# A change to a kernel

A Trainium2 kernel in raw Bass. Each change is traced through the code before it is run; then its result is given, and at the end why.

## The inputs

From the reference program:

~~~python
kernel_name = 'mk_metaformer_d2_conv_nhwc768_r2_f59fe3'
~~~

The reference program's inputs, by name, type and shape:

~~~text
x: float32 [1, 32, 32, 384]
L0_conv_qkv_w: float32 [1152, 384]
L0_conv_qkv_b: float32 [1152]
L0_conv_proj_w: float32 [384, 384]
L0_conv_proj_b: float32 [384]
L0_ffn_gate_w: float32 [8, 384]
L0_ffn_gate_b: float32 [8]
L0_ffn_w_fc: float32 [8, 1536, 384]
L0_ffn_b_fc: float32 [8, 1536]
L0_ffn_w_proj: float32 [8, 384, 1536]
L0_ffn_b_proj: float32 [8, 384]
L1_conv_wq: float32 [384, 384]
L1_conv_bq: float32 [384]
L1_conv_wk: float32 [384, 384]
L1_conv_bk: float32 [384]
L1_conv_wv: float32 [384, 384]
L1_conv_bv: float32 [384]
L1_conv_wo: float32 [384, 384]
L1_conv_bo: float32 [384]
L1_conv_attn_biases: float32 [12, 2]
L1_conv_ln1_g: float32 [384]
L1_conv_ln1_b: float32 [384]
L1_conv_ln3_g: float32 [384]
L1_conv_ln3_b: float32 [384]
L1_conv_w1: float32 [384, 1536]
L1_conv_b1: float32 [1536]
L1_conv_w2: float32 [1536, 384]
L1_conv_b2: float32 [384]
L1_ffn_gate_w: float32 [384, 6]
L1_ffn_gate_b: float32 [6]
L1_ffn_w1: float32 [6, 384, 1536]
L1_ffn_b1: float32 [6, 1536]
L1_ffn_w2: float32 [6, 1536, 384]
L1_ffn_b2: float32 [6, 384]
~~~

## The kernel

This version passes the check below. Parts that the changes do not touch are left out, as marked.

~~~python
from contextlib import ExitStack
from itertools import groupby
import numpy as np
import concourse.bass as bass
from concourse import mybir
F32 = mybir.dt.float32
F32R = mybir.dt.float32r
BF16 = mybir.dt.bfloat16
U32 = mybir.dt.uint32
I32 = mybir.dt.int32
ALU = mybir.AluOpType
ACT = mybir.ActivationFunctionType
AX = mybir.AxisListType
P = 128
T = 1024
C = 384
META = 4
W = C + META
F = 1536
NT = T // P
NC_ = C // P
NF = F // P
H = 12
D = C // H
HPC = P // D
SCALE = float(D) ** -0.5
HALF = 512
NH = T // HALF
S = 32
V = P // S
ROPE = 8
E0, E1 = 8, 6
EM = 8
TOP = 2
WIDE = 384
NB = WIDE // P
RANK_N = ((320, 256, 320, 320, 256, 256, 256, 256), (384, 256, 384, 384, 320, 320))
NARROW = 256
TILES = EM + TOP * T // NARROW
MOST = T // NARROW
ROWS = TILES + MOST + 2
REGION = T + NARROW
SLOTS = -(-(EM * REGION + WIDE) // T) * T
HALVES = 2
TH = NT // HALVES
QT = T // NARROW
H_RING = 3
HELD = 4 * C
STEPS = 9
QUARTER = 256
NQ = T // QUARTER
HEADS = (0, 4, 8, 1, 2, 3, 5, 6, 7, 9, 10, 11)
DONE_AT = (5, 8, 11)
POOL_HEADS = 2
ROW_DMAS = 4 * (HPC - 1) - (POOL_HEADS - 1)
GROUP = 4
NG = NF // GROUP
ROW_MAX = 96
XN_RING = 4
P_RING = 4
PAIR_RING = 2
PART = T // HPC
EVACS = 2 * HPC
PAIRS = H * NT // 2 - 1
LEAD = 13
NEG = 2
def build(nc, a, out):
    with ExitStack() as ctx:
        program(nc, a, out, ctx)
def maxima_order():
    order = []
    for h in range(H):
        for t in range(NT):
            order.append(("tile", h, t))
            if h and t == NEG - 1:
                order.append(("turn", h - 1, 0))
    order.append(("turn", H - 1, 0))
    return order
def maxima_at(u):
    return 1 + (u % NT == 0)
def alone_from():
    done, u = LEAD, 0
    while done < len(maxima_order()):
        done += maxima_at(u)
        u += 1
    return u
ALONE_FROM = alone_from()
def scores_at(u):
    return 0 if u >= ALONE_FROM and (u - ALONE_FROM) % 2 else 4
def program(nc, a, out, ctx):
    def sb(name, shape, dt=F32, where=ctx):
        return where.enter_context(nc.sbuf_tensor(name, shape, dt))
    def sem(name):
        return ctx.enter_context(nc.semaphore(name))
    grouped = [nc.dram_tensor(f"grouped{n}", (SLOTS, W), F32, kind="Internal").ap() for n in range(2)]
    residual = [nc.dram_tensor("residual0", (T + P, C), F32, kind="Internal").ap(), out]
    LN_PE = {0: 0, 1: NT, 3: 2 * NT, 4: 3 * NT, 5: 4 * NT}
    BY_HALVES = (1, 4, 5)
    ROOTS = {k: sum(2 if j in BY_HALVES else 1 for j in range(k)) for k in range(6)}
    XN = {0: 0, 1: NT, 3: 2 * NT, 4: 3 * NT, 5: 4 * NT}
# ... lines 101 to 117 left out
    def h_tile(f, n_own):
        at = f % (HELD // n_own) * n_own
        return held[:, at:at + n_own]
    ident = sb("ident", [P, P])
    bn_raw = sb("bn_raw", [P, NT, 6])
    bn_mv = sb("bn_mv", [P, NT, 2])
# ... lines 124 to 139 left out
    nothing = sb("nothing", [P, NB, META])
# ... lines 141 to 166 left out
    with ExitStack() as ff:
# ... lines 168 to 211 left out
        top_f = sb("top_f", [P, NT, 2], F32, ff)
        gates = sb("gates", [P, 4, NT], F32, ff)
        comb = sb("comb", [P, NT, 8], F32, ff)
        comb2 = sb("comb2", [P, NT, 8], F32, ff)
        combT = sb("combT", [8, T], F32, ff)
    y_tile = x_res
    bank = ctx.enter_context(nc.psum_tensor("bank", [P, 8, HALF], F32))
    G = {}
    def named(name):
        if name not in G:
            G[name] = sem(name)
        return G[name]
    EACH = {"qk_mm": NT, "qk": NT, "qk_tr": NT, "hi": NT, "lo": NT, "v_mm": NT, "v": NT,
# ... lines 225 to 228 left out
    def since(n, name, value):
        return named(name), n * EACH[name] + value
# ... lines 231 to 234 left out
        def load(name, dst, src):
            sp.dma_start(dst, src).then_inc(named(name), 16)
            loads[name] = loads.get(name, 0) + 16
        def attention_weights(n, pre):
            load(f"{pre}w", w_qkv[:, :, :], a[f"{pre}qkv"].rearrange("(c p) n -> p c n", p=P))
            load(f"{pre}w", b_qkv[:, :], a[f"{pre}bqkv"].partition_broadcast(P))
            load(f"{pre}bias_o", b_o[:, :], a[f"{pre}bo"].partition_broadcast(P))
# ... lines 242 to 262 left out
        def weights(n, pre, index, w1_src, w2_src):
            if index:
                sp.wait_ge(named(f"{pre}w1_lo"), NG * index)
            sp.dma_start(w1[:, :, :], w1_src.rearrange("(c p) n -> p c n", p=P)).then_inc(named(f"{pre}w1_in"), 16)
            if index:
                sp.wait_ge(named(f"{pre}w2_lo"), NG * index)
            sp.dma_start(w2[:, :, :], w2_src.rearrange("(c p) n -> p c n", p=P)).then_inc(named(f"{pre}w2_in"), 16)
        def later_experts(n, pre, n_e):
            src1 = a[f"{pre}w1"].rearrange("e k n -> (e k) n")
            src2 = a[f"{pre}w2"].rearrange("e k n -> (e k) n")
            sp.wait_ge(named("plan"), n + 1)
            for r in range(1, n_e):
                lane = sp.value_load(plan[0:1, 3, r:r + 1], min_val=0, max_val=n_e - 1)
                weights(n, pre, n + r, src1[bass.ds(lane * C, C), :], src2[bass.ds(lane * F, F), :])
        def put_residual(n, pre):
            for half in range(NH):
                of_half = slice(half * NT // NH, (half + 1) * NT // NH)
                sp.wait_ge(named("b2_add"), NT * n + (half + 1) * NT // NH)
                sp.dma_start(residual[n][half * HALF:half * HALF + HALF, :].rearrange("(t p) c -> p t c", p=P),
                             x_res[:, of_half, :]).then_inc(named(f"{pre}put"), 16)
            sp.dma_start(residual[n][T:T + P, :], x_res[:, 0, :]).then_inc(named(f"{pre}put"), 16)
# ... lines 284 to 321 left out
    TABLES = 9
    CONST = 16 * 5
    FFC = [32, 64, 80]
# ... lines 325 to 327 left out
        def step(ins):
            n[0] += 1
            ins.then_inc(done, 1)
            pool.wait_ge(done, n[0])
# ... lines 332 to 363 left out
    def tables(pool):
# ... lines 365 to 371 left out
        pool.iota(tile_no[:, :], pattern=[[1, ROWS]], base=0, channel_multiplier=0,
                  allow_small_or_imprecise_dtypes=True).then_inc(done, 1)
        pool.memset(rows[:, :, :], 0.0).then_inc(done, 1)
        pool.memset(nothing[:, :, :], 0.0).then_inc(done, 1)
        pool.iota(nobody[:, :], pattern=[[0, 1]], base=T + 1, channel_multiplier=1,
                  allow_small_or_imprecise_dtypes=True).then_inc(done, 1)
        rank_tables(pool)
        pool.iota(lanes[:, :], pattern=[[1, EM]], base=0, channel_multiplier=0,
                  allow_small_or_imprecise_dtypes=True).then_inc(done, 1)
        pool.wait_ge(done, TABLES)
    def runs(of):
        start = 0
        for value, group in groupby(of + (of[-1],) * (EM - len(of))):
            n = len(list(group))
            yield value, slice(start, start + n)
            start += n
    def rank_tables(pool):
        done, n = named("ranked"), 0
        for k in range(2):
            pool.iota(ranked[:, k, 0, 1:EM], pattern=[[-1, EM - 1]], base=EM - 2, channel_multiplier=0,
                      allow_small_or_imprecise_dtypes=True).then_inc(done, 1)
            pool.memset(ranked[:, k, 0, 0:1], 2.0e6).then_inc(done, 1)
            n += 2
# ... lines 395 to 402 left out
    def clear(pool):
        for to in grouped:
            pool.dma_start(to[:, :].rearrange("(p i t) c -> p i (t c)", p=P, t=NT),
                           rows[:, :, :].rearrange("p t c -> p (t c)").unsqueeze(1).to_broadcast(
                               [P, SLOTS // T, NT * W])).then_inc(named("cleared"), 16)
    def exchange(pool, n, pre, n_e):
# ... lines 409 to 419 left out
        PUT = 16
# ... lines 421 to 483 left out
    def low_by_pool(pool, pre, index):
        for i in range(NG):
            own = slice(F // NG * i, F // NG * (i + 1))
            pool.wait_ge(named(f"{pre}w1_hi"), NG * index + i + 1)
            pool.tensor_tensor(w1_lo[:, :, own], w1[:, :, own], w1_hi[:, :, own].bitcast(F32),
                               ALU.subtract).then_inc(named(f"{pre}w1_lo"), 1)
    def middle_rows(pool, n):
        for t in range(NT):
            pool.wait_ge(*since(n, "hi", t + 1))
            for j in range(POOL_HEADS):
                ins = pool.tensor_copy(k_stack[D:2 * D, j:H:HPC, t * P:(t + 1) * P],
                                       stage[D * j:D * j + D, t // 2 % 2, 2, :,
                                             P * (t % 2):P * (t % 2) + P].bitcast(F32))
                ins.then_inc(named("pool_rows"), 1)
        pool.wait_ge(*since(n, "pool_rows", POOL_HEADS * NT))
    def sum_pairs(pool, n):
        for g in range(PAIRS):
            pool.wait_ge(*since(n, "exp", 2 * g + 2))
            if g >= PAIR_RING:
                pool.wait_ge(*since(n, "den_mm", g - PAIR_RING + 1))
            pool.tensor_tensor(pairs[:, g % PAIR_RING, :], probs[:, 2 * g % P_RING, :],
                               probs[:, (2 * g + 1) % P_RING, :], ALU.add).then_inc(named("pair"), 1)
    @block.gpsimd
    def _(pool):
        pool.memset(ident[:, :], 0.0).then_inc(named("id0"), 1)
        pool.wait_ge(named("id0"), 1)
        pool.affine_select(out=ident[:, :], in_=ident[:, :], compare_op=ALU.not_equal, fill=1.0, base=0,
                           pattern=[[-1, P]], channel_multiplier=1).then_inc(named("ident"), 1)
        pool.wait_ge(named("ident"), 1)
        tables(pool)
        for n, pre in enumerate(("l0", "l1")):
            if n:
                pool.wait_ge(named("all_out"), 1)
            pool.memset(k_stack[ROW_MAX:ROW_MAX + 1, :, :].bitcast(F32), 1.0).then_inc(named("ones"), 1)
            pool.wait_ge(named("ones"), 2 * n + 1)
            pool.memset(ones_v[:, :], 1.0).then_inc(named("ones"), 1)
            if n:
                variate_tables(pool)
                pool.wait_ge(named("bias_of"), H)
            pool.wait_ge(named("ones"), 2 * n + 2)
            middle_rows(pool, n)
            acc = flat if n else x_res
            pool.wait_ge(named(f"{pre}bias_o"), 16)
            pool.wait_ge(named("xn"), NT * (3 if n else 1))
            for t in range(NT):
                pool.tensor_tensor(acc[:, t, :], acc[:, t, :], b_o[:, :], ALU.add).then_inc(named("bo"), 1)
            if not n:
                clear(pool)
            sum_pairs(pool, n)
            pool.wait_ge(*since(n, "att", NC_ * NT))
            low_by_pool(pool, pre, 0)
            if n:
                for t in range(NT):
                    tok = slice(t * P, (t + 1) * P)
                    pool.wait_ge(named("xT"), LN_PE[4] + t + 1)
                    pool.tensor_copy(rows_hi[:, t, 0:C].rearrange("p (c q) -> p c q", c=NC_),
                                     xT[:, :, tok]).then_inc(named("xT_hi"), 1)
                low_by_pool(pool, pre, 1)
            else:
                pool.wait_ge(named("cleared"), 16 * 2)
                pool.iota(row_token, pattern=[[P, NT]], base=1, channel_multiplier=1,
                          allow_small_or_imprecise_dtypes=True).then_inc(named("row_token"), 1)
                pool.wait_ge(*since(n, "proj_add", NT))
                pool.memset(h_hi[:, :, NARROW:WIDE].bitcast(F32), 0.0).then_inc(named("h_zero"), 1)
                pool.memset(h_lo[:, :, NARROW:WIDE].bitcast(F32), 0.0).then_inc(named("h_zero"), 1)
                pool.wait_ge(named("row_token"), 1)
                pool.wait_ge(named("h_zero"), 2)
            exchange(pool, n, pre, E1 if n else E0)
    @block.vector
    def _(dve):
        chain = [0]
        def step(ins):
            chain[0] += 1
            ins.then_inc(named("dve_chain"), 1)
            dve.wait_ge(named("dve_chain"), chain[0])
        def stats(src, t):
            step(dve.bn_stats(bn_raw[:, t, :], src[:, t, :]))
            dve.bn_aggr(bn_mv[:, t, :], bn_raw[:, t, :]).then_inc(named("stats"), 1)
        def root(k, variance, eps, half=None):
            of = slice(0, NT) if half is None else slice(half * NT // 2, (half + 1) * NT // 2)
            dve.tensor_scalar(var_eps[:, of], variance[:, of], eps, None, ALU.add).then_inc(named("var"), 1)
            dve.wait_ge(named("std"), ROOTS[k] + (half or 0) + 1)
            step(dve.reciprocal(rstd0[:, of], std[:, of]))
            step(dve.tensor_tensor(newton[:, of], rstd0[:, of], rstd0[:, of], ALU.mult))
            step(dve.tensor_tensor(newton[:, of], newton[:, of], var_eps[:, of], ALU.mult))
            step(dve.tensor_scalar(newton[:, of], newton[:, of], -0.5, 1.5, ALU.mult, ALU.add))
            step(dve.tensor_tensor(rstd[:, of], newton[:, of], rstd0[:, of], ALU.mult))
# ... lines 571 to 586 left out
        def normalize(k, src, eps, dst=None, half=None):
            tiles_of = range(NT) if half is None else range(half * NT // 2, (half + 1) * NT // 2)
            dve.wait_ge(named("stats"), XN[k] + tiles_of.stop)
            root(k, bn_mv[:, :, 1], eps, half)
            for t in tiles_of:
                if k == 1 and t == 0:
                    dve.wait_ge(named("cleared"), 16 * 2)
                if dst is None and t >= XN_RING:
                    dve.wait_ge(named("ln_tr"), LN_PE[k] + t - XN_RING + 1)
                to = dst[:, t, :] if dst is not None else xn[:, t % XN_RING, :]
                dve.tensor_scalar(to, src[:, t, :], bn_mv[:, t, 0:1], rstd[:, t:t + 1],
                                  ALU.subtract, ALU.mult).then_inc(named("xn"), 1)
# ... lines 599 to 646 left out
        def attention(n, pre):
            order = maxima_order()
            at = [0]
            def maxima(count):
                for _ in range(count):
                    if at[0] == len(order):
                        return
                    kind, h, t = order[at[0]]
                    dve.wait_ge(*since(n, "mx_mm", at[0] + 1))
                    pair = 2 * (at[0] % 2)
                    if kind == "tile":
                        ins = dve.tensor_reduce(row_max[:, h, t:t + 1], bank[:, pair:pair + 2, :], AX.XY, ALU.max)
# ... lines 659 to 663 left out
                    else:
                        if h >= 2:
                            dve.wait_ge(named(f"{pre}shifted{h % 2}"), 16 * (h // 2))
                        dve.tensor_copy(shift[:, h % 2, :], bank[0:NT, pair, 0:P]).then_inc(named("shift"), 1)
                    at[0] += 1
            def divide(c, t):
                tok = slice(t * P, (t + 1) * P)
                step(dve.reciprocal(den[:, c, tok], den[:, c, tok]))
                dve.tensor_tensor(attT[:, c, tok], attT[:, c, tok], den[:, c, tok],
                                  ALU.mult).then_inc(named("att"), 1)
# ... lines 674 to 699 left out
        def gating(k, n_e, half):
# ... lines 701 to 716 left out
            dve.wait_ge(named("gate_top"), NT * k + of.stop)
            dve.tensor_tensor(gates[:, 0, of], top[:, of, 1], top[:, of, 0], ALU.subtract).then_inc(named("gap"), 1)
            step(dve.tensor_copy(top_f[:, of, :], top_i[:, of, 0:TOP]))
            wide = [P, TH, EM]
# ... lines 721 to 725 left out
        def slots(k, n_e, half):
# ... lines 727 to 738 left out
            dve.wait_ge(named("gap_exp"), HALVES * k + half + 1)
            step(dve.tensor_scalar(gates[:, 2, of], gates[:, 1, of], 1.0, None, ALU.add))
            step(dve.reciprocal(gates[:, 3, of], gates[:, 2, of]))
            step(dve.tensor_tensor(gates[:, 2, of], gates[:, 1, of], gates[:, 3, of], ALU.mult))
            dve.tensor_copy(row_second[:, of], gates[:, 2, of])
            dve.tensor_tensor(row_excess[:, of], gates[:, 3, of], gates[:, 2, of],
                              ALU.subtract).then_inc(named("slots"), 1)
        def planning(k, n_e):
# ... lines 747 to 786 left out
        def output_bias(k):
            for j, gate in ((0, 3), (1, 2)):
                to = comb if j else comb2
                step(dve.tensor_tensor(to[:, :, :], pick[:, j],
                                       gates[:, gate, :].unsqueeze(2).to_broadcast([P, NT, EM]), ALU.mult))
            dve.tensor_tensor(comb[:, :, :], comb[:, :, :], comb2[:, :, :], ALU.add).then_inc(named("comb"), 1)
            for t in range(NT):
# ... lines 794 to 800 left out
        def high_weights(pre, index):
            dve.wait_ge(named(f"{pre}w1_in"), 16 * index + 16)
            for i in range(NG):
                own = slice(F // NG * i, F // NG * (i + 1))
                dve.tensor_copy(w1_hi[:, :, own], w1[:, :, own]).then_inc(named(f"{pre}w1_hi"), 1)
                low_weights(pre, index, False, i)
        def low_weights(pre, index, second, only=None):
            for i in range(NG) if only is None else (only,):
                if second:
                    own = slice(GROUP * i, GROUP * i + GROUP)
                    dve.wait_ge(named(f"{pre}w2_hi"), NG * index + i + 1)
                    dve.tensor_tensor(w2_lo[:, own, :], w2[:, own, :], w2_hi[:, own, :].bitcast(F32),
                                      ALU.subtract).then_inc(named(f"{pre}w2_lo"), 1)
                else:
                    own = slice(F // NG * i, F // NG * (i + 1))
                    dve.wait_ge(named(f"{pre}w1_hi"), NG * index + i + 1)
                    dve.tensor_tensor(w1_lo[:, :, own], w1[:, :, own], w1_hi[:, :, own].bitcast(F32),
                                      ALU.subtract).then_inc(named(f"{pre}w1_lo"), 1)
        def experts(k, pre, n_e):
            def rows_low(g):
                for b in range(NB):
                    own = slice(b * P, b * P + P)
                    dve.wait_ge(named(f"{pre}x_hi"), NB * g + (b + 1))
                    dve.tensor_tensor(xt_lo[:, :, own], bank[:, 3 + b, 0:C].rearrange("p (c q) -> p c q", c=NC_),
                                      xt_hi[:, :, own].bitcast(F32), ALU.subtract).then_inc(named(f"{pre}x_lo"), 1)
            rows_low(0)
            low_weights(pre, k, True)
            dve.wait_ge(named("plan"), k + 1)
            for r in range(n_e):
                n_tiles = dve.value_load(plan[0:1, 0, r:r + 1], min_val=1, max_val=MOST)
                first = dve.value_load(plan[0:1, 1, r:r + 1], min_val=0, max_val=TILES)
                first_block = dve.value_load(plan[0:1, 2, r:r + 1], min_val=0, max_val=TILES * NB)
                with dve.Fori(0, n_tiles) as i:
                    rows_low(first + i + 1)
                if r + 1 < n_e:
                    high_weights(pre, k + r + 1)
                    for i in range(NG):
                        if i < NG - 1:
                            dve.wait_ge(named(f"{pre}w2_free{i}"), first + n_tiles)
                        else:
                            dve.wait_ge(named(f"{pre}y_mm"), first_block + n_tiles * -(-RANK_N[k][r] // P))
                        if i == 0:
                            dve.wait_ge(named(f"{pre}w2_in"), 16 * (k + r + 1) + 16)
                        own = slice(GROUP * i, GROUP * i + GROUP)
                        dve.tensor_copy(w2_hi[:, own, :], w2[:, own, :]).then_inc(named(f"{pre}w2_hi"), 1)
                        low_weights(pre, k + r + 1, True, i)
        def take_back():
            for t in range(NT):
                dve.wait_ge(named(f"x_back{t // 2}"), 16)
                stats(x_res, t)
        def mlp(normalize_half):
            for t in range(NT):
                tok = slice(t * P, (t + 1) * P)
                dve.wait_ge(named("xT_hi"), t + 1)
                dve.tensor_tensor(xT_lo[:, :, tok], xT[:, :, tok],
                                  rows_hi[:, t, 0:C].rearrange("p (c q) -> p c q", c=NC_).bitcast(F32),
                                  ALU.subtract).then_inc(named("xT_low"), 1)
            low_weights("l1", 0, True)
            for q in range(QT):
                for f in range(NF):
                    at = NF * q + f
                    dve.wait_ge(named("hT_hi"), at + 1)
                    dve.tensor_tensor(h_lo[:, f, 0:NARROW], h_tile(f, NARROW),
                                      h_hi[:, f, 0:NARROW].bitcast(F32), ALU.subtract).then_inc(named("hT_low"), 1)
# ... lines 865 to 868 left out
        def add_outputs(q):
            for t in range(NT // QT * q, NT // QT * (q + 1)):
                dve.wait_ge(named("ff_y"), t + 1)
                dve.tensor_tensor(x_res[:, t, :], x_res[:, t, :], bank[:, 6 + t % 2, 0:C],
                                  ALU.add).then_inc(named("ff_add"), 1)
                dve.wait_ge(named("ff_add"), t + 1)
                stats(x_res, t)
        def route(k, pre, n_e):
            for half in range(HALVES):
                gating(k, n_e, half)
                slots(k, n_e, half)
            planning(k, n_e)
            output_bias(k)
            experts(k, pre, n_e)
        dve.wait_ge(named("x_in"), 32)
        for t in range(NT):
# ... lines 885 to 894 left out
        project(1, "l1", flat, lambda half: normalize(4, flat, 1e-5, None, half))
        mlp(lambda half: normalize(5, x_res, 1e-5, flat, half))
        route(1, "l1", E1)
    @block.scalar
    def _(act):
        preloads = [0]
        def root(k, half=None):
            of = slice(0, NT) if half is None else slice(half * NT // 2, (half + 1) * NT // 2)
            act.wait_ge(named("var"), ROOTS[k] + (half or 0) + 1)
            act.activation(std[:, of], var_eps[:, of], ACT.Sqrt).then_inc(named("std"), 1)
        def to_xT(k, aff=None, between=None, then=None):
            if aff is not None:
                act.wait_ge(named("const"), CONST)
            if k in BY_HALVES:
                root(k, 0)
            if between is not None:
                between()
            for t in range(NT):
                if k in BY_HALVES and t == TH:
                    root(k, 1)
                    if then is not None:
                        preload(then)
                act.wait_ge(named("ln_tr"), LN_PE[k] + t + 1)
                tok = slice(t * P, (t + 1) * P)
                if aff is None:
                    ins = act.activation(xT[:, :, tok], bank[:, t % 4, 0:C].rearrange("p (c q) -> p c q", c=NC_),
                                         ACT.Copy)
                else:
                    for c in range(NC_):
                        ins = act.activation(xT[:, c, tok], bank[:, t % 4, c * P:(c + 1) * P], ACT.Identity,
                                             scale=affine[:, aff, 0, c:c + 1], bias=affine[:, aff, 1, c:c + 1])
                ins.then_inc(named("xT"), 1)
        def high_halves(n, pre):
            for t in range(NT):
                act.wait_ge(*since(n, "qk_tr", t + 1))
                if t % 2 == 0 and t >= 4:
                    act.wait_ge(named(f"{pre}first{t // 2 % 2}"), 16 * 3 * (t // 4))
                    act.wait_ge(named(f"{pre}stack{t // 2 % 2}"), 16 * ROW_DMAS * (t // 4))
                    act.wait_ge(*since(n, "act_rows", 2 * (t - 2)))
                    act.wait_ge(*since(n, "pool_rows", 2 * (t - 2)))
                for i in range(2):
                    ins = act.activation(stage[:, t // 2 % 2, 2 * i, :, P * (t % 2):P * (t % 2) + P],
                                         bank[:, 6 + i, 0:C].rearrange("p (c q) -> p c q", c=NC_), ACT.Copy)
                ins.then_inc(named("hi"), 1)
                act.wait_ge(*since(n, "hi", t + 1))
                for j in range(HPC):
                    for stack, kind in ((q_stack, 0), (k_stack, 2)):
                        ins = act.activation(stack[0:D, j:H:HPC, t * P:(t + 1) * P],
                                             stage[D * j:D * j + D, t // 2 % 2, kind, :,
                                                   P * (t % 2):P * (t % 2) + P].bitcast(F32), ACT.Copy)
                    if j in (0, HPC - 1):
                        ins.then_inc(named("act_rows"), 1)
        def softmax(n, pre):
            def keep(h, i):
                part, sums = divmod(i, 2)
                c, j = divmod(HEADS[h], HPC)
                to = den if sums else attT
                act.activation(to[D * j:D * j + D, c, part * PART:part * PART + PART],
                               bank[D * part:D * part + D, 6 + h % 2, sums * PART:sums * PART + PART],
                               ACT.Copy).then_inc(named("acc_copy"), 1)
            act.wait_ge(*since(n, "v_mm", NT))
            for u in range(H * NT):
                h, kt = divmod(u, NT)
                act.wait_ge(*since(n, "st", u + 1))
                if u >= P_RING:
                    act.wait_ge(*since(n, "pv", u - P_RING + 1))
                    act.wait_ge(*since(n, "pair", min((u - P_RING) // 2 + 1, PAIRS)))
                b = scores_at(u)
                act.activation(probs[:, u % P_RING, :], bank[:, b:b + 2, :].rearrange("p a b -> p (a b)"), ACT.Exp,
                               scale=SCALE).then_inc(named("exp"), 1)
                if h and 3 <= kt < 7:
                    act.wait_ge(*since(n, "pv", NT * h))
                    act.wait_ge(*since(n, "den_mm", NT // 2 * h))
                    keep(h - 1, 2 * (kt - 3))
                    keep(h - 1, 2 * (kt - 3) + 1)
            act.wait_ge(*since(n, "pv", NT * H))
            act.wait_ge(*since(n, "den_mm", PAIRS))
            for i in range(EVACS):
                keep(H - 1, i)
        def preload(func):
            act.activation(idle[:, :], ident[0:1, 0:1], func).then_inc(named("preload"), 1)
            preloads[0] += 1
            act.wait_ge(named("preload"), preloads[0])
        def high_weights(pre, index, second):
            for i in range(NG):
                if i == 0:
                    act.wait_ge(named(f"{pre}w2_in" if second else f"{pre}w1_in"), 16 * index + 16)
                if second:
                    own = slice(GROUP * i, GROUP * i + GROUP)
                    act.activation(w2_hi[:, own, :], w2[:, own, :], ACT.Copy).then_inc(named(f"{pre}w2_hi"), 1)
                else:
                    own = slice(F // NG * i, F // NG * (i + 1))
                    act.activation(w1_hi[:, :, own], w1[:, :, own], ACT.Copy).then_inc(named(f"{pre}w1_hi"), 1)
        def mlp_gelu():
            act.wait_ge(named("ffc"), FFC[1])
            for q in range(QT):
                for f in range(NF):
                    at = NF * q + f
                    act.wait_ge(named("ff_h"), at + 1)
                    if at >= HELD // NARROW:
                        act.wait_ge(named("hT_low"), at - HELD // NARROW + 1)
                    act.activation(h_tile(f, NARROW), bank[:, f % H_RING, 0:NARROW], ACT.Gelu,
                                   bias=b1[:, E0 + E1, f:f + 1]).then_inc(named("ff_g"), 1)
                    act.wait_ge(named("ff_g"), at + 1)
                    act.activation(h_hi[:, f, 0:NARROW], h_tile(f, NARROW),
                                   ACT.Copy).then_inc(named("hT_hi"), 1)
        def experts(k, pre, n_e, func, row):
            def rows_high(g):
                for b in range(NB):
                    own = slice(b * P, b * P + P)
                    act.wait_ge(named(f"{pre}x_tr"), NB * g + (b + 1))
                    act.activation(xt_hi[:, :, own], bank[:, 3 + b, 0:C].rearrange("p (c q) -> p c q", c=NC_),
                                   ACT.Copy).then_inc(named(f"{pre}x_hi"), 1)
            def gelus(g, n_own, lane):
                for f in range(NF):
                    act.wait_ge(named(f"{pre}h"), g * NF + (f + 1))
                    if f >= HELD // n_own:
                        act.wait_ge(named(f"{pre}h_lo"), g * NF + (f - HELD // n_own + 1))
                    act.activation(h_tile(f, n_own), bank[:, f % H_RING, 0:n_own], func,
                                   bias=b1[:, bass.ds(lane + row, 1), f]).then_inc(named(f"{pre}g"), 1)
                    act.wait_ge(named(f"{pre}g"), g * NF + (f + 1))
                    act.activation(h_hi[:, f, 0:n_own], h_tile(f, n_own),
                                   ACT.Copy).then_inc(named(f"{pre}h_hi"), 1)
            preload(func)
            rows_high(0)
            act.wait_ge(named("plan"), k + 1)
            for r in range(n_e):
                n_own = RANK_N[k][r]
                blocks = -(-n_own // P)
                n_tiles = act.value_load(plan[0:1, 0, r:r + 1], min_val=1, max_val=MOST)
                first = act.value_load(plan[0:1, 1, r:r + 1], min_val=0, max_val=TILES)
                first_block = act.value_load(plan[0:1, 2, r:r + 1], min_val=0, max_val=TILES * NB)
                lane = act.value_load(plan[0:1, 3, r:r + 1], min_val=0, max_val=n_e - 1)
                with act.Fori(0, n_tiles) as i:
                    g = first + i
                    gb = first_block + i * blocks
                    gelus(g, n_own, lane)
                    rows_high(g + 1)
                    act.wait_ge(named(f"{pre}whose"), STEPS * g + 7)
                    act.wait_ge(named(f"{pre}y_out"), gb * 16 + 16)
                    for b in range(blocks):
                        own = min(P, n_own - b * P)
                        act.wait_ge(named(f"{pre}y_mm"), gb + (b + 1))
                        act.activation(y_tile[0:own, b, :], bank[0:own, 6 + b % 2, 0:C], ACT.Copy,
                                       scale=gate[0:own, b:b + 1]).then_inc(named(f"{pre}y_sb"), 1)
        def gap(k):
            for half in range(HALVES):
                of = slice(TH * half, TH * half + TH)
                act.wait_ge(named("gap"), HALVES * k + half + 1)
                act.activation(gates[:, 1, of], gates[:, 0, of], ACT.Exp).then_inc(named("gap_exp"), 1)
        root(0)
        to_xT(0)
        high_halves(0, "l0")
        softmax(0, "l0")
        high_weights("l0", 0, False)
        to_xT(1, then=ACT.Exp)
        gap(0)
        high_weights("l0", 0, True)
        experts(0, "l0", E0, ACT.Gelu_apprx_tanh, 0)
        root(2)
        root(3)
        to_xT(3, 0)
        high_halves(1, "l1")
        softmax(1, "l1")
        high_weights("l1", 0, False)
        to_xT(4, 1, then=ACT.Gelu)
        high_weights("l1", 0, True)
        mlp_gelu()
        to_xT(5, between=lambda: high_weights("l1", 1, False), then=ACT.Exp)
        gap(1)
        high_weights("l1", 1, True)
        experts(1, "l1", E1, ACT.Gelu, E0)
    @block.tensor
    def _(pe):
        def transposes(k, after=None):
            pe.wait_ge(named("ident"), 1)
            for t in range(NT):
                if t < 4 and after is not None:
                    after(t)
                turn(k, t)
            pe.wait_ge(named("xT"), LN_PE[k] + NT)
        def turn(k, t):
            pe.wait_ge(named("xn"), XN[k] + t + 1)
            if t >= 4:
                pe.wait_ge(named("xT"), LN_PE[k] + t - 3)
            tile = flat[:, t, :] if k in (1, 5) else xn[:, t % XN_RING, :]
            for c in range(NC_):
                ins = pe.transpose(bank[:, t % 4, c * P:(c + 1) * P], tile[:, c * P:(c + 1) * P], ident[:, :])
            ins.then_inc(named("ln_tr"), 1)
        def gate_scores(n, k, n_e, t):
            pe.wait_ge(named("xT"), LN_PE[k] + t + 1)
            if t == 0:
                pe.wait_ge(named("const"), CONST)
            at = t % TH * EM
            for c in range(NC_):
                ins = pe.matmul(bank[:, 4 + t // TH, at:at + n_e], xT[:, c, t * P:(t + 1) * P], w_gate[:, n, c, 0:n_e],
                                start=(c == 0), stop=(c == NC_ - 1))
            ins.then_inc(named("gate_mm"), 1)
        def positions(n, half):
            pe.wait_ge(named("routed"), HALVES * n + half + 1)
            to = bank[:, 6 + half, 0:TH * EM].rearrange("p (t e) -> p t e", t=TH)
            for i in range(TH):
                t = TH * half + i
                ins = pe.matmul(to[:, i, :], tri[:, :], routed[:, t, :], start=True, stop=(t == 0))
                for was in range(t):
                    ins = pe.matmul(to[:, i, :], ones_b[:, :], routed[:, was, :], start=False, stop=(was == t - 1))
            if half == HALVES - 1:
                for t in range(NT):
                    ins = pe.matmul(bank[:, 7, TH * EM:TH * EM + EM], ones_b[:, :], routed[:, t, :],
                                    start=(t == 0), stop=(t == NT - 1))
            ins.then_inc(named("counted"), 1)
        def gates_by_halves(n, k, n_e, after):
            for t in range(NT):
                if t < 4:
                    after(t)
                if t == TH:
                    gate_scores(n, k, n_e, t - 1)
                turn(k, t)
                if t and t != TH:
                    gate_scores(n, k, n_e, t - 1)
                if t == NT - 2:
                    positions(n, 0)
            gate_scores(n, k, n_e, NT - 1)
            positions(n, 1)
        def qkv(n, pre):
            pe.wait_ge(named(f"{pre}w"), 32)
            def product(t, i):
                for c in range(NC_):
                    ins = pe.matmul(bank[:, 3 * (t % 2) + i, 0:C], xT[:, c, t * P:(t + 1) * P],
                                    w_qkv[:, c, C * i:C * i + C], start=(c == 0), stop=(c == NC_ - 1))
                return ins
            for t in range(NT + 1):
                if t < NT:
                    if t >= 2:
                        pe.wait_ge(*since(n, "v", t - 1))
                    product(t, 0)
                    product(t, 1).then_inc(named("qk_mm"), 1)
                if t:
                    u = t - 1
                    pe.wait_ge(*since(n, "qk", u + 1))
                    if u:
                        pe.wait_ge(*since(n, "lo", u))
                    for i in range(2):
                        for c in range(NC_):
                            ins = pe.transpose(bank[:, 6 + i, c * P:(c + 1) * P],
                                               qk_tok[:, C * i + c * P:C * i + c * P + P], ident[:, :])
                    ins.then_inc(named("qk_tr"), 1)
                if t < NT:
                    product(t, 2).then_inc(named("v_mm"), 1)
            pe.wait_ge(*since(n, "lo", NT))
            pe.wait_ge(*since(n, "v", NT))
        def attention(n, pre):
            order = maxima_order()
            at = [0]
            for i in range(2):
                pe.wait_ge(named(f"{pre}first{i}"), 16 * 3 * NQ // 2)
            for by in ("act_rows", "pool_rows"):
                pe.wait_ge(*since(n, by, 2 * NT - 1))
            pe.wait_ge(named("ones"), 2 * (n + 1))
            if n:
                pe.wait_ge(named("bias_of"), H)
            def maxima(count):
                for _ in range(count):
                    if at[0] == len(order):
                        return
                    kind, h, t = order[at[0]]
                    if at[0] >= 2:
                        was, h2, t2 = order[at[0] - 2]
                        if was == "tile":
                            pe.wait_ge(*since(n, "mx_read", NT * h2 + t2 + 1))
                        else:
                            pe.wait_ge(*since(n, "shift", h2 + 1))
                    pair = 2 * (at[0] % 2)
                    tok = slice(t * P, (t + 1) * P)
                    head = HEADS[h]
                    if kind == "tile":
                        if h == NC_ and t == 0:
                            for i in range(2):
                                pe.wait_ge(named(f"{pre}stack{i}"), 16 * ROW_DMAS * NQ // 2)
                            for by in ("act_rows", "pool_rows"):
                                pe.wait_ge(*since(n, by, 2 * NT))
                        own = t // (HALF // P)
                        for half in range(NH):
                            diag = n and half == own
                            ins = pe.matmul(bank[:, pair + half, :], q_stack[0:ROW_MAX, head, tok],
                                            k_stack[0:ROW_MAX, head, half * HALF:half * HALF + HALF],
                                            start=True, stop=not diag)
                            if diag:
                                o = t * P - own * HALF
                                ins = pe.matmul(bank[:, pair + half, o:o + P], bias_of[:, head, :], key_of[:, :],
                                                start=False, stop=True)
                    else:
                        pe.wait_ge(*since(n, "neg", h + 1))
                        ins = pe.transpose(bank[0:NT, pair, 0:P], neg_max[:, h, :], ident[:, :])
                    ins.then_inc(named("mx_mm"), 1)
                    at[0] += 1
            def values(u):
                h, kt = divmod(u, NT)
                pe.wait_ge(*since(n, "exp", u + 1))
                if kt == 0 and h >= 2:
                    pe.wait_ge(*since(n, "acc_copy", EVACS * (h - 1)))
                head = HEADS[h]
                for j in range(HPC):
                    ins = pe.matmul(bank[D * j:D * j + D, 6 + h % 2, 0:PART], v_tok[:, kt, D * head:D * head + D],
                                    probs[:, u % P_RING, PART * j:PART * j + PART],
                                    start=(kt == 0), stop=(kt == NT - 1), skip_group_check=True)
                if u >= 2 * PAIRS:
                    for j in range(HPC):
                        ins = pe.matmul(bank[D * j:D * j + D, 6 + h % 2, PART:2 * PART], ones_v[:, :],
                                        probs[:, u % P_RING, PART * j:PART * j + PART],
                                        start=False, stop=(kt == NT - 1), skip_group_check=True)
                ins.then_inc(named("pv"), 1)
            def denominators(g):
                h, i = divmod(g, NT // 2)
                pe.wait_ge(*since(n, "pair", g + 1))
                for j in range(HPC):
                    ins = pe.matmul(bank[D * j:D * j + D, 6 + h % 2, PART:2 * PART], ones_v[:, :],
                                    pairs[:, g % PAIR_RING, PART * j:PART * j + PART],
                                    start=False, stop=(i == NT // 2 - 1), skip_group_check=True)
                ins.then_inc(named("den_mm"), 1)
            maxima(LEAD)
            def transposed_scores(u):
                h, kt = divmod(u, NT)
                head = HEADS[h]
                if kt == 0:
                    pe.wait_ge(named(f"{pre}shifted{h % 2}"), 16 * (h // 2 + 1))
                if u == ALONE_FROM:
                    pe.wait_ge(*since(n, "mx_read", H * NT))
                    pe.wait_ge(*since(n, "shift", H))
                b = scores_at(u)
                if u and scores_at(u - 1) == b:
                    pe.wait_ge(*since(n, "exp", u))
                elif u:
                    pe.wait_ge(*since(n, "exp", u - 1))
                own = kt // (HALF // P)
                for half in range(NH):
                    diag = n and half == own
                    ins = pe.matmul(bank[:, b + half, :], k_stack[0:ROW_MAX + 1, head, kt * P:(kt + 1) * P],
                                    q_stack[0:ROW_MAX + 1, head, half * HALF:half * HALF + HALF],
                                    start=True, stop=not diag)
                    if diag:
                        o = kt * P - own * HALF
                        ins = pe.matmul(bank[:, b + half, o:o + P], key_of[:, :], bias_of[:, head, :],
                                        start=False, stop=True)
                ins.then_inc(named("st"), 1)
            for u in range(0, H * NT, 2):
                transposed_scores(u)
                maxima(maxima_at(u) + maxima_at(u + 1))
                transposed_scores(u + 1)
                if u:
                    values(u - 2)
                    values(u - 1)
                if u >= 4:
                    denominators(u // 2 - 2)
            values(H * NT - 2)
            denominators(PAIRS - 1)
            values(H * NT - 1)
        def project(n, pre):
            pe.wait_ge(named("w_o"), 16 * (n + 1))
            pe.wait_ge(*since(n, "exp", H * NT))
            for t in range(NT):
                pe.wait_ge(*since(n, "att", NT * (NC_ - 1) + t + 1))
                if t >= 4:
                    pe.wait_ge(*since(n, "proj_add", t - 3))
                for c in range(NC_):
                    ins = pe.matmul(bank[:, t % 4, 0:C], attT[:, c, t * P:(t + 1) * P], w_o[:, c, :],
                                    start=(c == 0), stop=(c == NC_ - 1))
                ins.then_inc(named("proj"), 1)
        def output_bias(k, n_e, ffc):
            pe.wait_ge(named("comb"), k + 1)
            pe.wait_ge(named("ffc"), ffc)
            for t in range(NT):
                if t >= 2:
                    pe.wait_ge(named("combT"), NT * k + t - 1)
                pe.transpose(bank[0:EM, 4 + t % 2, 0:P], comb[:, t, :], ident[:, :]).then_inc(named("comb_tr"), 1)
            for t in range(NT):
                pe.wait_ge(named("combT"), NT * k + t + 1)
                if t >= 2:
                    pe.wait_ge(named("b2_add"), NT * k + t - 1)
                pe.matmul(bank[:, 6 + t % 2, 0:C], combT[0:n_e, t * P:(t + 1) * P], b2[0:n_e, :],
                          start=True, stop=True).then_inc(named("b2_mm"), 1)
            pe.wait_ge(named("b2_add"), NT * (k + 1))
        def experts(k, pre, n_e):
            def rows_turned(g):
                pe.wait_ge(named(f"{pre}x_in"), g * 16 + 16)
                for b in range(NB):
                    for c in range(NC_):
                        ins = pe.transpose(bank[:, 3 + b, c * P:(c + 1) * P], x_tile[:, b, c * P:(c + 1) * P],
                                           ident[:, :])
                    ins.then_inc(named(f"{pre}x_tr"), 1)
            rows_turned(0)
            pe.wait_ge(named("plan"), k + 1)
            for r in range(n_e):
                n_own = RANK_N[k][r]
                blocks = -(-n_own // P)
                n_tiles = pe.value_load(plan[0:1, 0, r:r + 1], min_val=1, max_val=MOST)
                first = pe.value_load(plan[0:1, 1, r:r + 1], min_val=0, max_val=TILES)
                first_block = pe.value_load(plan[0:1, 2, r:r + 1], min_val=0, max_val=TILES * NB)
                with pe.Fori(0, n_tiles) as i:
                    g = first + i
                    gb = first_block + i * blocks
                    pe.wait_ge(named(f"{pre}x_lo"), NB * g + NB)
                    for f in range(NF):
                        if f % (NF // NG) == 0:
                            pe.wait_ge(named(f"{pre}w1_lo"), NG * (k + r) + f // (NF // NG) + 1)
                        if f >= H_RING:
                            pe.wait_ge(named(f"{pre}g"), g * NF + (f - H_RING + 1))
                        n_mm = 0
                        for w_part, x_part in ((w1_lo, xt_hi), (w1_hi, xt_lo), (w1_hi, xt_hi)):
                            for c in range(NC_):
                                ins = pe.matmul(bank[:, f % H_RING, 0:n_own], w_part[:, c, f * P:(f + 1) * P],
                                                x_part[:, c, 0:n_own], start=(n_mm == 0), stop=(n_mm == 3 * NC_ - 1))
                                n_mm += 1
                        ins.then_inc(named(f"{pre}h"), 1)
                    rows_turned(g + 1)
                    for b in range(blocks):
                        if b >= 2:
                            pe.wait_ge(named(f"{pre}y_sb"), gb + (b - 1))
                        for f in range(NF):
                            if b == 0:
                                if f % GROUP == 0:
                                    pe.wait_ge(named(f"{pre}w2_lo"), NG * (k + r) + f // GROUP + 1)
                                pe.wait_ge(named(f"{pre}h_lo"), g * NF + (f + 1))
                            for h_part, w_part in ((h_lo, w2_hi), (h_hi, w2_lo), (h_hi, w2_hi)):
                                ins = pe.matmul(bank[:, 6 + b % 2, 0:C], h_part[:, f, b * P:b * P + P], w_part[:, f, :],
                                                start=(f == 0 and h_part is h_lo),
                                                stop=(f == NF - 1 and w_part is w2_hi and h_part is h_hi))
                            if b == blocks - 1 and f % GROUP == GROUP - 1 and f < NF - 1:
                                ins.then_inc(named(f"{pre}w2_free{f // GROUP}"), 1)
                        ins.then_inc(named(f"{pre}y_mm"), 1)
        def mlp():
            def hidden(q):
                pe.wait_ge(named("xT_low"), NT // QT * (q + 1))
                tok = slice(q * NARROW, (q + 1) * NARROW)
                for f in range(NF):
                    pe.wait_ge(named("l1w1_lo"), f // (NF // NG) + 1)
                    if q or f >= H_RING:
                        pe.wait_ge(named("ff_g"), NF * q + f - H_RING + 1)
                    n_mm = 0
                    for w_part, low in ((w1_lo, False), (w1_hi, True), (w1_hi, False)):
                        for c in range(NC_):
                            x_part = xT_lo[:, c, tok] if low else rows_hi[:, 2 * q:2 * q + 2, c * P:(c + 1) * P]
                            ins = pe.matmul(bank[:, f % H_RING, 0:NARROW], w_part[:, c, f * P:(f + 1) * P], x_part,
                                            start=(n_mm == 0), stop=(n_mm == 3 * NC_ - 1))
                            n_mm += 1
                    ins.then_inc(named("ff_h"), 1)
            def outputs(q):
                for i in range(NT // QT):
                    t = NT // QT * q + i
                    if t >= 2:
                        pe.wait_ge(named("ff_add"), t - 1)
                    pe.matmul(bank[:, 6 + t % 2, 0:C], ones[0:1, :], b2[0:1, :], start=True, stop=False)
                    for f in range(NF):
                        if i == 0:
                            pe.wait_ge(named("hT_low"), NF * q + f + 1)
                            pe.wait_ge(named("l1w2_lo"), f // GROUP + 1)
                        for last, (h_part, w_part) in enumerate(((h_lo, w2_hi), (h_hi, w2_lo), (h_hi, w2_hi))):
                            ins = pe.matmul(bank[:, 6 + t % 2, 0:C], h_part[:, f, i * P:(i + 1) * P],
                                            w_part[:, f, :], start=False, stop=(f == NF - 1 and last == 2))
                    ins.then_inc(named("ff_y"), 1)
            pe.wait_ge(named("ffc"), FFC[1])
            for q in range(QT):
                hidden(q)
                outputs(q)
        transposes(0)
        qkv(0, "l0")
        attention(0, "l0")
        project(0, "l0")
        gates_by_halves(0, 1, E0, lambda t: pe.wait_ge(*since(0, "proj_add", t + 5)))
        output_bias(0, E0, FFC[0])
        experts(0, "l0", E0)
        transposes(3)
        qkv(1, "l1")
        attention(1, "l1")
        project(1, "l1")
        transposes(4, lambda t: pe.wait_ge(*since(1, "proj_add", t + 5)))
        mlp()
        gates_by_halves(1, 5, E1, lambda t: pe.wait_ge(named("ff_g"), QT * NF))
        output_bias(1, E1, FFC[2])
        experts(1, "l1", E1)
def kernel(**inputs):
    import concourse.bacc as bacc
    from concourse.bass_utils import run_bass_kernel_spmd
    i = {k: np.asarray(v) for k, v in inputs.items()}
    def turned(w):
        return np.ascontiguousarray(np.swapaxes(w, -1, -2))
    def by_channel(v, n):
        return np.ascontiguousarray(np.moveaxis(v.reshape(v.shape[:-1] + (n, P)), -1, 0))
    pair = np.arange(ROPE, dtype=np.float32)
    angles = np.arange(T, dtype=np.float32)[:, None] / (np.float32(10000.0) ** (np.float32(2.0) * pair / np.float32(D)))
    trig = np.stack([np.cos(angles), np.sin(angles)]).astype(np.float32).reshape(2, NT, P, ROPE).transpose(2, 0, 1, 3)
    arrays = {
        "x": i["x"].reshape(T, C),
        "trig": trig,
        "affine": np.stack([by_channel(np.stack([i["L1_conv_ln1_g"], i["L1_conv_ln1_b"]]), NC_),
                            by_channel(np.stack([i["L1_conv_ln3_g"], i["L1_conv_ln3_b"]]), NC_)], axis=1),
        "l0qkv": turned(i["L0_conv_qkv_w"]), "l0bqkv": i["L0_conv_qkv_b"],
        "l0wo": turned(i["L0_conv_proj_w"]), "l0bo": i["L0_conv_proj_b"],
        "l0gate_w": turned(i["L0_ffn_gate_w"]), "l0gate_b": i["L0_ffn_gate_b"],
        "l0w1": turned(i["L0_ffn_w_fc"]), "l0w2": turned(i["L0_ffn_w_proj"]), "l0b2": i["L0_ffn_b_proj"],
        "b1": by_channel(np.concatenate([i["L0_ffn_b_fc"], i["L1_ffn_b1"], i["L1_conv_b1"][None]]), NF),
        "l1qkv": np.concatenate([i["L1_conv_wq"], i["L1_conv_wk"], i["L1_conv_wv"]], axis=1),
        "l1bqkv": np.concatenate([i["L1_conv_bq"], i["L1_conv_bk"], i["L1_conv_bv"]]),
        "l1wo": i["L1_conv_wo"], "l1bo": i["L1_conv_bo"],
        "attn_biases": turned(i["L1_conv_attn_biases"]),
        "mlp_w1": i["L1_conv_w1"], "mlp_w2": i["L1_conv_w2"], "mlp_b2": i["L1_conv_b2"][None],
        "l1gate_w": i["L1_ffn_gate_w"], "l1gate_b": i["L1_ffn_gate_b"],
        "l1w1": i["L1_ffn_w1"], "l1w2": i["L1_ffn_w2"], "l1b2": i["L1_ffn_b2"],
    }
    nc = bacc.Bacc("TRN2", target_bir_lowering=False, num_devices=1)
    arrays = {f"in_{k}": np.ascontiguousarray(v) for k, v in arrays.items()}
    aps = {k[3:]: nc.dram_tensor(k, v.shape, mybir.dt.from_np(v.dtype), kind="ExternalInput").ap()
           for k, v in arrays.items()}
    out = nc.dram_tensor("out_x", (T + P, C), F32, kind="ExternalOutput").ap()
    build(nc, aps, out)
    r = run_bass_kernel_spmd(nc, [arrays], core_ids=[0])
    return r.results[0]["out_x"][:T].reshape(1, 32, 32, C)
~~~

## The check

Each version is built for the chip and then run in the instruction-level simulator with its race detector on. The run must end, and the outputs must be finite and agree with the reference within bounds. A version can fail by a data race, a semaphore race, a deadlock, NaN or inf, wrong values, a read of memory that it has not written, or a refusal by the build. The simulator fills memory that was never written with NaN and refuses most reads of bytes that still belong to an earlier tile. The race detector takes semaphore waits and drains, with what follows from them, as order. Queue order serves between TensorE's matmuls and transposes, except in the row-tile case below; on another engine it does not order a compute instruction's write after an earlier compute instruction's read, whatever the distance. It also counts as data races, when nothing orders them, two engines on one PSUM bank and 32-partition quadrant, reads included; two matmuls from different row tiles of one tiling mode into one bank and quadrant; and two Pool instructions in which different Q7 cores both read or both write the same 16 partitions, the cores being counted from each operand's start partition. A wait on an engine's compute instruction covers its earlier compute instructions. Most reads of SBUF or PSUM bytes last written under another tensor's name are refused, padding included.

## Change 1, to the kernel above

~~~diff
--- before.py
+++ after.py
@@ -1064,8 +1064,12 @@
         gap(1)
         high_weights("l1", 1, True)
         experts(1, "l1", E1, ACT.Gelu, E0)
+    BUSY = {"experts": 12, "mlp": 10, "gates": 10}
     @block.tensor
     def _(pe):
+        def busy(count, at):
+            for _ in range(count):
+                pe.matmul(bank[:, at, C:C + P], ident[:, :], ident[:, :], start=True, stop=True)
         def transposes(k, after=None):
             pe.wait_ge(named("ident"), 1)
             for t in range(NT):
@@ -1104,6 +1108,7 @@
                                     start=(t == 0), stop=(t == NT - 1))
             ins.then_inc(named("counted"), 1)
         def gates_by_halves(n, k, n_e, after):
+            busy(BUSY["gates"], 7)
             for t in range(NT):
                 if t < 4:
                     after(t)
@@ -1274,6 +1279,7 @@
                 pe.matmul(bank[:, 6 + t % 2, 0:C], combT[0:n_e, t * P:(t + 1) * P], b2[0:n_e, :],
                           start=True, stop=True).then_inc(named("b2_mm"), 1)
             pe.wait_ge(named("b2_add"), NT * (k + 1))
+            busy(BUSY["experts"], 0)
         def experts(k, pre, n_e):
             def rows_turned(g):
                 pe.wait_ge(named(f"{pre}x_in"), g * 16 + 16)
@@ -1353,6 +1359,7 @@
                                             w_part[:, f, :], start=False, stop=(f == NF - 1 and last == 2))
                     ins.then_inc(named("ff_y"), 1)
             pe.wait_ge(named("ffc"), FFC[1])
+            busy(BUSY["mlp"], 0)
             for q in range(QT):
                 hidden(q)
                 outputs(q)
~~~

### Trace

1. The hunks in order.
   - The `BUSY` dict gives 12, 10 and 10 matmuls.
   - `busy(count, at)` issues `pe.matmul(bank[:, at, C:C + P], ident, ident, start=True, stop=True)`. It writes columns 384:512 of bank `at`, on 128 partitions, and carries no semaphore.
   - `gates_by_halves` gains `busy(10, 7)` before its loop, for both layers.
   - PE `output_bias` gains `busy(12, 0)` after its `b2_add` wait, for both layers.
   - PE `mlp` gains `busy(10, 0)` after the `ffc` wait, once.

2. Operands. C + P = 384 + 128 = 512 = HALF, so the slice ends exactly at the bank. Stationary and moving operands are both [128, 128] F32 in SBUF, and the output is F32 in PSUM, within one bank. `ident` is written by Pool's memset and affine_select. PE runs `pe.wait_ge(named("ident"), 1)` in `transposes(0)` before any `busy`, which closes the read.

3. Does the widened footprint matter? Columns 384:512 are unused by most [.., 0:C] tenants. The Trainium skill, "PSUM — Partial Sum Buffer", says that collisions go by bank and quadrant, disjoint columns included. Every other engine still reading the bank therefore counts.

4. `gates_by_halves(0, ...)`, bank 7. The last softmax head, h = 11, is in bank 6 + 11 % 2 = 7, read by ACT's `keep(H - 1, i)` for i = 0..7. `project(0)` waits `att` up to 8 * 2 + 7 + 1 = 24. The last divide, c = 2 and t = 7, reads `attT` and `den` columns 896:1024, which are part 3, filled by keeps 6 and 7. The DVE wait on `acc_copy` is in left-out lines, but the data consumed comes from those last copies on ACT. `proj_add` reads banks 0 to 3, as `project` writes `bank[:, t % 4, 0:C]`. No conflict is shown here.

5. Are accumulation bits hurt in bank 7? `start=True` clears the bank's bits. `positions` later opens each group with `start=True` and no group is open at the `busy`. Bits stay harmless.

6. `output_bias(0)` and `busy(12, 0)`. Bank 0 was last written by `turn(1, 4)` and read by ACT's `to_xT`. `gate_scores(..., NT - 1)` waits `xT` for tile 7, which covers tile 4. Afterwards `comb_tr` uses banks 4 and 5, `b2_mm` banks 6 and 7, and `rows_turned` banks 3 to 5. Bank 0 is next taken by PE itself, with `start=(n_mm == 0)`. Layer 1 goes the same way with k = 5. This is ordered.

7. `mlp` and `busy(10, 0)`. `transposes(4, ...)` ends with `pe.wait_ge(named("xT"), LN_PE[k] + NT)`, so ACT has read banks 0 to 3. The `proj_add` reads of bank 0 are covered too: tile 0's by the wait for `t + 5`, and that of t = 4 by `after(0)`, which waits value 5. `hidden(0)` starts on bank 0 in PE order. The `xT` wait closes it.

8. `gates_by_halves(1, 5, ...)` follows `mlp()` directly. The last `outputs(3)` has i = 0, 1, so t = 6, 7.
   - t = 6 waits `ff_add` ≥ 5 and writes bank 6.
   - t = 7 waits `ff_add` ≥ 6 and writes bank 7, then increments `ff_y` to 8.
   - PE's next instructions are the 10 `busy` matmuls into bank 7; no wait stands between.
   - DVE `add_outputs(3)` at t = 7 waits `ff_y` ≥ 8 and then reads `bank[:, 6 + t % 2, 0:C]`, which is bank 7 on all four quadrants.

9. Could something else hold PE back? `after(t)`, which waits `ff_g` ≥ QT * NF, comes after `busy` and concerns ACT. `turn(5, 0)` waits `xn`, which does follow from the last `stats` and so from `ff_add`, but it too comes after `busy`. The `ff_add` values waited on reach only 6, tile 5 in bank 7. Tile 7's read, `ff_add` = 8, is unordered with the new writes. Before the change, PE's next use of bank 7 was `positions`, behind `xn` and `routed`.

10. Does the overlap really occur? The read starts as `ff_y` fires, and that is when PE streams ten matmuls of 128 columns into the same bank. Even on lucky timing nothing orders the pair. The left-out MLP lines are on DVE and put no wait on PE between the last `outputs(3)` matmul and the fillers; PE's `mlp` is printed in full.

11. Weighing: the bank 0 fillers and layer 0's bank 7 filler are ordered. Layer 1's bank 7 filler meets DVE's read of tile 7 with no order, a PSUM bank conflict on every schedule. No deadlock arises, since no semaphore changed, and values would not alter, as columns differ. The forecast is a data race on bank 7 between PE's `busy` and DVE's `add_outputs`.

Verdict before the run: it fails with a data race (chance of passing: 4 in 100).

### Result

The version failed with a data race.

~~~text
PsumBankConflict: PSUM bank conflict (core 0): DVE READ(bank) and the earlier PE WRITE(bank) both use PSUM bank 7, partitions 0-31, and nothing orders them: the earlier instruction is PE instruction #5200 and engine DVE is only synchronized with PE instructions through #5190.
Prior Instruction I-18901 :  PE Matmult out=[dt.float32@bank_set+3968:[[4096, 128], [1, 128]]] in=[dt.float32@ident_set:[[128, 128], [1, 128]], dt.float32@ident_set:[[128, 128], [1, 128]]] start_tensor_calc=True stop_tensor_calc=True tile_size=(128, 128) tile_position=(0, 0) 
Current Instruction I-6132 : DVE TensorTensor wait:S[ff_y]>=8 out=[dt.float32@x_res_set+2688:[[3072, 128], [1, 384]]] in=[dt.float32@x_res_set+2688:[[3072, 128], [1, 384]], dt.float32@bank_set+3584:[[4096, 128], [1, 384]]] op=AluOpType.add  update:S[ff_add]++1
~~~

## Trying a fix

Steps 8 and 9 found this fault. PE instruction #5200 is the tenth `busy(BUSY["gates"], 7)` matmul; DVE, waiting `ff_y` >= 8, is synchronized with PE only through #5190. A repair needs a bank without outstanding readers. Bank 5 is one in both layers, and fillers there need no new wait.

~~~diff
--- before.py
+++ after.py
@@ -1109,5 +1109,5 @@
             ins.then_inc(named("counted"), 1)
         def gates_by_halves(n, k, n_e, after):
-            busy(BUSY["gates"], 7)
+            busy(BUSY["gates"], 5)
             for t in range(NT):
                 if t < 4:
~~~

Bank 5 last held attention scores, and `project` waits for every `exp` before PE goes on. Layer 1's `mlp` uses banks 0 to 2, 6 and 7, and `transposes(4)` banks 0 to 3. The next tenant is `gate_scores`, by PE itself with `start=True`, and its reader waits on that. No count or wait changes, so no deadlock is added. The remaining risk is a reader in left-out lines or a later fault at a bank 0 filler. Chance of passing: 93 in 100.

The patched version passed the check.

The run confirms that the conflict is gone and that no other fault shows in the checker; the patched version was not run on a chip. The patch cures the fault by moving the fillers to a bank with no outstanding reader. It adds no wait, so the fillers may still overlap DVE's last `add_outputs`, and nothing of the change is given up. Both layers moved in one edit, so layer 0's former place in bank 7 was not tested alone. The try says that a repair needs a bank without outstanding readers; that is too strict, since a PE wait for `ff_add` ≥ 8 before layer 1's fillers would order the pair in bank 7 as well. Its statement that the reader of `gate_scores` waits on those matmuls rests on left-out lines.

## Why change 1 failed

The deciding rule is in the check: two engines on one PSUM bank and quadrant need an order, even on disjoint columns. The Trainium skill's PSUM page states the same for hardware.

Before the change, PE's next write to bank 7 was in `positions(1, 1)`, after `turn(5, 7)` had waited for the last `xn`. The second half of `normalize` waits for all eight `stats`, and `stats` for tile 7 comes after `ff_add` ≥ 8.

A chip run would be exposed too (not run): by that page, overlapping accesses raise `PSUM_COLLISION`, and colliding reads mostly return wrong data.

The trace in hindsight. The forecast was right, and steps 8 and 9 decided it. Step 11 is false where it says "values would not alter, as columns differ": for the chip, the PSUM page reports that colliding reads at disjoint columns mostly return wrong data. Step 9 says that the `xn` wait of `turn(5, 0)` follows from the last `stats`, which the printed lines do not support: `normalize` runs by halves here, and its first half waits `stats` only up to `XN[5] + 4`, which covers tiles 0 to 3. The verdict does not rest on it, since that wait comes after the fillers. Step 4 rests partly on DVE lines left out, the wait on `acc_copy`. The patched version keeps both bank 0 fillers, which settles for the checker that steps 6 and 7 closed soundly. Layer 0's bank 7 filler moved as well, so step 4 stays untested by that pass.

To carry over. When filler matmuls are added to a PSUM bank, list every other engine's reads and writes of that bank, in the quadrants that the filler writes, at each call site. For each one before the filler, find the PE wait that covers it; for each one after, find that engine's wait that covers the filler. Unused columns give no protection.
